# Shorter tail for the last batch: reordered projections, per-row-tile normalisation on the vector engine, and a split final output and store

A Trainium2 kernel in raw Bass, reviewed for correctness before it was run.

## The reference

~~~python
import numpy as np
import jax
import jax.numpy as jnp
def _softmax(x, axis=-1):
    return jax.nn.softmax(x, axis=axis)
def _gelu(x):
    return jax.nn.gelu(x, approximate=True)
def _silu(x):
    return jax.nn.silu(x)
def _sigmoid(x):
    return jax.nn.sigmoid(x)
def _layernorm(x, axis=-1, eps=1e-05):
    m = jnp.mean(x, axis=axis, keepdims=True)
    v = jnp.var(x, axis=axis, keepdims=True)
    return (x - m) / jnp.sqrt(v + eps)
def _scatter_add(tgt, idx, src, axis=0):
    return tgt.at[idx].add(src)
def _segment_sum(src, seg, n):
    return jax.ops.segment_sum(src, seg, n)
kernel_name = 'mk_adj_resnorm_d1_adj_r2_c05e53'
def setup_inputs(seed: int=0):
    np.random.seed(seed)
    _w = jnp.asarray
    def _rec_inputs():
        import jax
        import jax.numpy as jnp
        _gk = jax.random.key(seed)
        x = -0.0004039 + 1 * jax.random.normal(jax.random.fold_in(_gk, 1), (32, 256, 384), jnp.float32)
        _a = jax.random.bernoulli(jax.random.fold_in(_gk, 2), 0.03125, (32, 256, 256))
        _af = _a.astype(jnp.float32)
        adj = _af
        return (x, adj)
    x, adj = _rec_inputs()
    def _L0_gnn_setup():
        import jax, jax.numpy as jnp
        import numpy as np
        B, L, H = (8, 1024, 384)
        LN_EPS = 1e-12
        key = jax.random.key(seed)
        ks = jax.random.split(key, 10)
        hidden_state = jax.random.normal(ks[0], (B, L, H), dtype=jnp.float32)
        adjacency = jax.random.randint(ks[1], (B, L, L), 0, 2).astype(jnp.float32)
        bound = 1.0 / np.sqrt(H)
        W_left = jax.random.normal(ks[2], (H, H), dtype=jnp.float32) * np.sqrt(2.0 / (H + H))
        b_left = jax.random.uniform(ks[3], (H,), minval=-bound, maxval=bound, dtype=jnp.float32)
        W_self = jax.random.normal(ks[4], (H, H), dtype=jnp.float32) * np.sqrt(2.0 / (H + H))
        b_self = jax.random.uniform(ks[5], (H,), minval=-bound, maxval=bound, dtype=jnp.float32)
        W_right = jax.random.normal(ks[6], (H, H), dtype=jnp.float32) * np.sqrt(2.0 / (H + H))
        b_right = jax.random.uniform(ks[7], (H,), minval=-bound, maxval=bound, dtype=jnp.float32)
        gamma = jnp.ones((H,), dtype=jnp.float32)
        beta = jnp.zeros((H,), dtype=jnp.float32)
        return {'hidden_state': hidden_state, 'adjacency': adjacency, 'W_left': W_left, 'b_left': b_left, 'W_self': W_self, 'b_self': b_self, 'W_right': W_right, 'b_right': b_right, 'gamma': gamma, 'beta': beta}
    _L0_gnn_all = _L0_gnn_setup()
    _L0_gnn_in = {k: v for k, v in _L0_gnn_all.items() if k in ('W_left', 'b_left', 'W_self', 'b_self', 'W_right', 'b_right', 'gamma', 'beta')}
    del _L0_gnn_all
    return {'x': x, 'adj': adj, 'L0_gnn_W_left': _L0_gnn_in['W_left'], 'L0_gnn_b_left': _L0_gnn_in['b_left'], 'L0_gnn_W_self': _L0_gnn_in['W_self'], 'L0_gnn_b_self': _L0_gnn_in['b_self'], 'L0_gnn_W_right': _L0_gnn_in['W_right'], 'L0_gnn_b_right': _L0_gnn_in['b_right'], 'L0_gnn_gamma': _L0_gnn_in['gamma'], 'L0_gnn_beta': _L0_gnn_in['beta']}
def reference(x, adj, L0_gnn_W_left, L0_gnn_b_left, L0_gnn_W_self, L0_gnn_b_self, L0_gnn_W_right, L0_gnn_b_right, L0_gnn_gamma, L0_gnn_beta):
    import jax
    import jax.numpy as jnp
    def _L0_gnn_ref(hidden_state, adjacency, W_left, b_left, W_self, b_self, W_right, b_right, gamma, beta):
        import jax, jax.numpy as jnp
        import numpy as np
        B, L, H = (8, 1024, 384)
        LN_EPS = 1e-12
        h = hidden_state
        d = h.shape[-1]
        n = h.shape[1]
        u = jnp.einsum('bld,bmd->blm', h, h) / jnp.sqrt(jnp.asarray(d, h.dtype))
        p = jax.nn.softmax(u, axis=-1)
        delta = p * adjacency
        attn = delta / (jnp.sum(delta, axis=2, keepdims=True) + 1e-10)
        h_left = jnp.einsum('bld,ed->ble', h, W_left) + b_left
        h_self = jnp.einsum('bld,ed->ble', h, W_self) + b_self
        h_right = jnp.einsum('bld,ed->ble', h, W_right) + b_right
        i = jnp.arange(n)[:, None]
        j = jnp.arange(n)[None, :]
        attn_left = jnp.where(j > i, attn, 0.0)
        attn_right = jnp.where(j < i, attn, 0.0)
        diag_a = jnp.diagonal(attn, axis1=1, axis2=2)
        ctx = jnp.einsum('blm,bmd->bld', attn_left, h_left) + diag_a[..., None] * h_self + jnp.einsum('blm,bmd->bld', attn_right, h_right)
        mu = jnp.mean(ctx, axis=-1, keepdims=True)
        var = jnp.mean(jnp.square(ctx - mu), axis=-1, keepdims=True)
        o = (ctx - mu) / jnp.sqrt(var + LN_EPS) * gamma + beta
        return jax.nn.relu(o)
    x = _layernorm(x + _L0_gnn_ref(x, adj, L0_gnn_W_left, L0_gnn_b_left, L0_gnn_W_self, L0_gnn_b_self, L0_gnn_W_right, L0_gnn_b_right, L0_gnn_gamma, L0_gnn_beta), axis=-1)
    return x
_drawn_inputs = setup_inputs
def setup_inputs(seed=0):
    import zlib
    import numpy as np
    out = dict(_drawn_inputs(seed))
    spreads = {'L0_gnn_gamma': (1.0, 0.2), 'L0_gnn_beta': (0.0, 0.1)}
    factors = {'L0_gnn_b_self': 8.0}
    for name, (base, spread) in spreads.items():
        noise = np.random.default_rng([zlib.crc32(name.encode()), seed]).standard_normal(out[name].shape)
        drawn = base * np.exp(spread * noise) if base else spread * noise
        out[name] = jnp.asarray(drawn.astype(out[name].dtype))
    for name, factor in factors.items():
        out[name] = (out[name] * factor).astype(out[name].dtype)
    return out
~~~

## The kernel before

This version passed the check below.

~~~python
from contextlib import ExitStack
import concourse.bass as bass
from concourse import mybir
P = 128
UNROLL = 4
F32 = mybir.dt.float32
F32R = mybir.dt.float32r
ALU = mybir.AluOpType
ACT = mybir.ActivationFunctionType
AX = mybir.AxisListType.X
LN1_EPS = 1e-12
LN2_EPS = 1e-5
SUM_EPS = 1e-10
class Batch:
    def __init__(self, turn, u):
        self.turn, self.u = turn, u
        self.b = UNROLL * turn + u if isinstance(turn, int) else None
    def plus(self, d):
        return Batch(self.turn, self.u + d)
    def exists(self, batches):
        return self.b is None or 0 <= self.b < batches
    def n(self, per, c=0):
        return self.turn * (UNROLL * per) + (self.u * per + c)
    def slot(self, ring):
        return self.u % ring
    def loads(self, ring, c=0):
        return self.turn * (16 * UNROLL // ring) + 16 * (self.u // ring + c)
def every_batch(eng, batches, one):
    turns = batches // UNROLL
    for u in range(UNROLL):
        one(Batch(0, u))
    with eng.Fori(1, turns - 1) as turn:
        for u in range(UNROLL):
            one(Batch(turn, u))
    for u in range(UNROLL):
        one(Batch(turns - 1, u))
def gnn_resnorm(nc, x, x_t, adj, wt_left, b_left, wt_self, b_self, wt_right, b_right, gamma, beta, out):
    BATCHES, L, H = x.shape
    T = L // P
    C = H // P
    assert T == 2 and C == 3 and BATCHES % UNROLL == 0
    SCALE = 1.0 / float(H) ** 0.5
    LEFT, RIGHT, SELF = range(3)
    WARM_UP = 16
    GROUPS = [(LEFT, 0), (RIGHT, 0), (LEFT, 1), (RIGHT, 1), (SELF, 0), (SELF, 1)]
    NG, NSPLIT, PBANKS = 6, 4, 4
    BANK = 512
    ONE = H
    HE = H + 2
    R = 32
    Q = P // R
    FULL, MASK_LEFT, MASK_RIGHT = range(3)
    ATTEND = [
        [(MASK_LEFT, 0, 0), (MASK_RIGHT, 0, 1), (FULL, 1, 2)],
        [(FULL, 2, 1), (MASK_LEFT, 1, 2), (MASK_RIGHT, 1, 3)],
    ]
    with ExitStack() as ctx:
        def sb(name, shape, dt=F32):
            return ctx.enter_context(nc.sbuf_tensor(name, shape, dt))
        def psum(name, shape):
            return ctx.enter_context(nc.psum_tensor(name, shape, F32))
        def sem(name):
            return ctx.enter_context(nc.semaphore(name))
        ident = sb("ident", [P, P])
        zeros = sb("zeros", [P, HE], F32R)
        minus_half = sb("minus_half", [P, 2 * T])
        w_raw = [sb(f"w_raw{w}", [P, C, H]) for w in range(3)]
        w_hi = [sb(f"w_hi{w}", [P, C, H], F32R) for w in range(3)]
        w_lo = [sb(f"w_lo{w}", [P, C, H], F32R) for w in range(3)]
        bias = [sb(f"bias{w}", [P, HE]) for w in range(3)]
        gamma_sb = sb("gamma_sb", [P, H])
        beta_sb = sb("beta_sb", [P, H])
        x_sb = [sb(f"x_sb{i}", [P, T, H]) for i in range(UNROLL)]
        xt_sb = [sb(f"xt_sb{i}", [P, C, L]) for i in range(UNROLL)]
        adj_sb = [sb(f"adj_sb{i}", [P, T, L]) for i in range(UNROLL)]
        xt_hi = [sb(f"xt_hi{i}", [P, C, L], F32R) for i in range(UNROLL)]
        xt_lo = [sb(f"xt_lo{i}", [P, C, L], F32R) for i in range(UNROLL)]
        z_sum = [sb(f"z_sum{i}", [P, T]) for i in range(2)]
        diag = [sb(f"diag{i}", [P, T]) for i in range(2)]
        y_sb = [sb(f"y_sb{i}", [P, T, H]) for i in range(2)]
        out_sb = [sb(f"out_sb{i}", [P, T, H]) for i in range(2)]
        row_max = sb("row_max", [P, T])
        neg_max = sb("neg_max", [P, T])
        delta = sb("delta", [P, T, L])
        on_diag = sb("on_diag", [P, T, P])
        turned = sb("turned", [P, Q * T * T * R])
        dt_raw = sb("dt_raw", [P, Q, T * T, R])
        dt_full = sb("dt_full", [P, 2, T * T, P], F32R)
        dt_left = sb("dt_left", [P, 2, T, P], F32R)
        dt_right = sb("dt_right", [P, 2, T, P], F32R)
        proj_hi = sb("proj_hi", [P, NSPLIT, HE], F32R)
        proj_lo = sb("proj_lo", [P, NSPLIT, HE], F32R)
        stats1 = sb("stats1", [P, T, 6])
        stats2 = sb("stats2", [P, T, 6])
        moments = sb("moments", [P, 2 * T, 2])
        denom = sb("denom", [P, T])
        eps = sb("eps", [P, 2 * T])
        var_eps = sb("var_eps", [P, 2 * T])
        rstd = [sb(f"rstd{i}", [P, 2 * T]) for i in range(2)]
        shift = [sb(f"shift{i}", [P, 2 * T]) for i in range(2)]
        normed = sb("normed", [P, T, H])
        scaled = sb("scaled", [P, T, H])
        shifted = sb("shifted", [P, T, H])
        ps_scores = psum("ps_scores", [P, T, L])
        ps_warm = psum("ps_warm", [P, P])
        ps_proj = [psum(f"ps_proj{i}", [P, BANK]) for i in range(PBANKS)]
        ps_ctx = psum("ps_ctx", [P, T, BANK])
        x_loaded = [sem(f"x_loaded{i}") for i in range(UNROLL)]
        xt_loaded = [sem(f"xt_loaded{i}") for i in range(UNROLL)]
        adj_loaded = [sem(f"adj_loaded{i}") for i in range(UNROLL)]
        w_loaded = [sem(f"w_loaded{w}") for w in range(3)]
        biases_loaded = sem("biases_loaded")
        vectors_loaded = sem("vectors_loaded")
        stored = [sem(f"stored{i}") for i in range(2)]
        ident_zeroed = sem("ident_zeroed")
        ident_ready = sem("ident_ready")
        minus_half_ready = sem("minus_half_ready")
        zeros_ready = sem("zeros_ready")
        ones_ready = sem("ones_ready")
        moments_ready = sem("moments_ready")
        w_hi_ready = sem("w_hi_ready")
        w_lo_ready = [sem(f"w_lo_ready{w}") for w in range(3)]
        banks_opened = sem("banks_opened")
        scores_ready = sem("scores_ready")
        turned_ready = sem("turned_ready")
        turned_stored = sem("turned_stored")
        dt_loaded = sem("dt_loaded")
        proj_ready = sem("proj_ready")
        ctx_ready = sem("ctx_ready")
        xt_hi_ready = sem("xt_hi_ready")
        neg_max_ready = sem("neg_max_ready")
        exp_ready = sem("exp_ready")
        dt_hi_ready = sem("dt_hi_ready")
        proj_hi_ready = sem("proj_hi_ready")
        proj_seeded = sem("proj_seeded")
        ctx_seeded = sem("ctx_seeded")
        normed_ready = sem("normed_ready")
        out_ready = sem("out_ready")
        xt_lo_ready = sem("xt_lo_ready")
        row_max_ready = sem("row_max_ready")
        delta_ready = sem("delta_ready")
        diag_ready = sem("diag_ready")
        dt_lo_ready = sem("dt_lo_ready")
        proj_lo_ready = sem("proj_lo_ready")
        stats1_ready = sem("stats1_ready")
        moments1_ready = sem("moments1_ready")
        denom_ready = sem("denom_ready")
        eps_ready = sem("eps_ready")
        var_eps_ready = sem("var_eps_ready")
        shift_ready = sem("shift_ready")
        y_ready = sem("y_ready")
        stats2_ready = sem("stats2_ready")
        moments2_ready = sem("moments2_ready")
        triangles_ready = sem("triangles_ready")
        rstd_ready = sem("rstd_ready")
        scaled_ready = [sem(f"scaled_ready{t}") for t in range(T)]
        shifted_ready = [sem(f"shifted_ready{t}") for t in range(T)]
        x_rows = x.rearrange("b (t p) h -> b p t h", p=P)
        xt_rows = x_t.rearrange("b (c p) l -> b p c l", p=P)
        adj_rows = adj.rearrange("b (t p) m -> b p t m", p=P)
        out_rows = out.rearrange("b (t p) h -> b p t h", p=P)
        def bank(at, g):
            assert UNROLL * NG % PBANKS == 0
            return (at.u * NG + g) % PBANKS
        dt_dram = nc.dram_tensor("dt_dram", [P, Q * T * T * R], F32, kind="Internal")
        dt_rows = dt_dram.rearrange("(a c) (q e) -> q c a e", c=R, q=Q)
        block = ctx.enter_context(nc.Block())
        @block.sync
        def _(sp):
            def load(b, slot):
                sp.dma_start(xt_sb[slot][:], xt_rows[b]).then_inc(xt_loaded[slot], 16)
                sp.dma_start(x_sb[slot][:], x_rows[b]).then_inc(x_loaded[slot], 16)
                sp.dma_start(adj_sb[slot][:], adj_rows[b]).then_inc(adj_loaded[slot], 16)
            def turn(at):
                sp.wait_ge(turned_ready, at.n(1, 1))
                sp.dma_start(dt_dram[:], turned[:]).then_inc(turned_stored, 16)
                sp.wait_ge(turned_stored, at.n(16, 16))
                for q in range(Q):
                    sp.dma_start(dt_raw[q * R:(q + 1) * R].rearrange("p a k r -> p a (k r)"), dt_rows[q]).then_inc(dt_loaded, 16)
            sp.dma_start(xt_sb[0][:], xt_rows[0]).then_inc(xt_loaded[0], 16)
            biases = (b_left, b_right, b_self)
            for w, wt in ((LEFT, wt_left), (RIGHT, wt_right), (SELF, wt_self)):
                sp.dma_start(w_raw[w][:], wt.rearrange("(c p) e -> p c e", p=P)).then_inc(w_loaded[w], 16)
                if w == LEFT:
                    for v in range(3):
                        sp.dma_start(bias[v][:, 0:H], biases[v].partition_broadcast(P)).then_inc(biases_loaded, 16)
                    sp.dma_start(adj_sb[0][:], adj_rows[0]).then_inc(adj_loaded[0], 16)
                    sp.dma_start(xt_sb[1][:], xt_rows[1]).then_inc(xt_loaded[1], 16)
            for to, vector in ((gamma_sb, gamma), (beta_sb, beta)):
                sp.dma_start(to[:], vector.partition_broadcast(P)).then_inc(vectors_loaded, 16)
            sp.dma_start(adj_sb[1][:], adj_rows[1]).then_inc(adj_loaded[1], 16)
            for b in range(2):
                sp.dma_start(x_sb[b][:], x_rows[b]).then_inc(x_loaded[b], 16)
            turn(Batch(0, 0))
            for b in range(2, UNROLL):
                load(b, b)
            def store(at):
                sp.wait_ge(out_ready, at.n(T, T))
                sp.dma_start(out_rows[at.n(1)], out_sb[at.slot(2)][:]).then_inc(stored[at.slot(2)], 16)
            def one(at):
                ahead, behind, nxt = at.plus(2), at.plus(-2), at.plus(1)
                if behind.exists(BATCHES):
                    if ahead.exists(BATCHES):
                        sp.wait_ge(y_ready, behind.n(T, T))
                        load(ahead.n(1), ahead.slot(UNROLL))
                if nxt.exists(BATCHES):
                    turn(nxt)
                if behind.exists(BATCHES):
                    store(behind)
            every_batch(sp, BATCHES, one)
            end = Batch(BATCHES // UNROLL, 0)
            store(end.plus(-2))
            store(end.plus(-1))
            for s in stored:
                sp.wait_ge(s, 16 * (BATCHES // 2))
        @block.tensor
        def _(pe):
            def product(to, pairs, seeded):
                passes = [(s[i], m[j]) for s, m in pairs for i, j in ((0, 0), (0, 1), (1, 0))]
                for k, (stationary, moving) in enumerate(passes):
                    mm = nc.tensor.matmul(to, stationary, moving, start=(k == 0 and not seeded),
                                          stop=(k == len(passes) - 1), skip_group_check=seeded)
                return mm
            def xt(at, c, a, b):
                par = at.slot(UNROLL)
                return xt_hi[par][:, c, a:b], xt_lo[par][:, c, a:b]
            def scores(at):
                pe.wait_ge(xt_lo_ready, at.n(1, 1))
                if at.b != 0:
                    pe.wait_ge(delta_ready, at.n(1, 0))
                for t in range(T):
                    mm = product(ps_scores[:, t, :], [(xt(at, c, t * P, (t + 1) * P), xt(at, c, 0, L)) for c in range(C)], False)
                mm.then_inc(scores_ready, 1)
            def project(at, g):
                w, t = GROUPS[g]
                if at.b == 0 and t == 0:
                    pe.wait_ge(w_lo_ready[w], 1)
                pe.wait_ge(proj_seeded, at.n(NG, g + 1))
                product(ps_proj[bank(at, g)][:, 0:H],
                        [(xt(at, c, t * P, (t + 1) * P), (w_hi[w][:, c, :], w_lo[w][:, c, :])) for c in range(C)],
                        True).then_inc(proj_ready, 1)
            def attend(at, t):
                if t == 0:
                    pe.wait_ge(triangles_ready, at.n(2 * T, 2 * T))
                pe.wait_ge(ctx_seeded, at.n(T, t + 1))
                from_ = (dt_full, dt_left, dt_right)
                for which, blk, g in ATTEND[t]:
                    pe.wait_ge(proj_lo_ready, at.n(NSPLIT, g + 1))
                    hi, lo = (from_[which][:, half, blk, :] for half in range(2))
                    m_hi, m_lo = proj_hi[:, g, :], proj_lo[:, g, :]
                    for s, m in ((hi, m_hi), (hi, m_lo), (lo, m_hi)):
                        mm = nc.tensor.matmul(ps_ctx[:, t, 0:HE], s, m, start=False, stop=True, skip_group_check=True)
                mm.then_inc(ctx_ready, 1)
            pe.wait_ge(zeros_ready, 1)
            for to in (*(p[:, 0:HE] for p in ps_proj), *(ps_ctx[:, t, 0:HE] for t in range(T))):
                mm = nc.tensor.matmul(to, zeros[:, 0:P], zeros[:], start=True, stop=True)
            mm.then_inc(banks_opened, 1)
            pe.wait_ge(ident_ready, 1)
            for _ in range(WARM_UP):
                nc.tensor.transpose(ps_warm[:], ident[:], ident[:])
            first = Batch(0, 0)
            scores(first)
            def one(at):
                nxt = at.plus(1)
                project(at, 0)
                project(at, 1)
                if nxt.exists(BATCHES):
                    scores(nxt)
                for g in range(2, NG):
                    project(at, g)
                for t in range(T):
                    attend(at, t)
            every_batch(pe, BATCHES, one)
        @block.scalar
        def _(act):
            def split_xt(at):
                act.wait_ge(xt_loaded[at.slot(UNROLL)], at.loads(UNROLL, 1))
                nc.scalar.activation(xt_hi[at.slot(UNROLL)][:], xt_sb[at.slot(UNROLL)][:], ACT.Copy).then_inc(xt_hi_ready, 1)
            def exps(at):
                act.wait_ge(row_max_ready, at.n(1, 1))
                nc.scalar.activation(neg_max[:], row_max[:], ACT.Copy, scale=-SCALE).then_inc(neg_max_ready, 1)
                act.wait_ge(neg_max_ready, at.n(1, 1))
                for t in range(T):
                    nc.scalar.activation(ps_scores[:, t, :], ps_scores[:, t, :], ACT.Exp, bias=neg_max[:, t:t + 1],
                                         scale=SCALE, accum_out=z_sum[at.slot(2)][:, t:t + 1]).then_inc(exp_ready, 1)
            def seed_proj(at, g):
                w, _ = GROUPS[g]
                if g >= PBANKS:
                    act.wait_ge(proj_lo_ready, at.n(NSPLIT, g - PBANKS + 1))
                elif at.b != 0 and g + 2 < NSPLIT:
                    act.wait_ge(proj_lo_ready, at.n(NSPLIT, g + 2 + 1 - NSPLIT))
                elif at.b != 0:
                    act.wait_ge(ctx_seeded, at.n(T, g + 2 + 1 - NSPLIT - T))
                to = HE if w == SELF else H
                nc.scalar.activation(ps_proj[bank(at, g)][:, 0:to], bias[w][:, 0:to], ACT.Copy).then_inc(proj_seeded, 1)
            def split_proj(at, g):
                act.wait_ge(proj_ready, at.n(NG, g + 1))
                nc.scalar.activation(proj_hi[:, g, 0:H], ps_proj[bank(at, g)][:, 0:H], ACT.Copy).then_inc(proj_hi_ready, 1)
            def split_delta(at):
                act.wait_ge(dt_loaded, at.n(64, 64))
                nc.scalar.activation(dt_full[:, 0, :, :].rearrange("p k (a r) -> p k a r", a=Q),
                                     dt_raw[:].rearrange("p a k r -> p k a r"), ACT.Copy).then_inc(dt_hi_ready, 1)
            def seed_ctx(at, t):
                act.wait_ge(proj_ready, at.n(NG, NSPLIT + t + 1))
                if t == 0:
                    act.wait_ge(diag_ready, at.n(T, T))
                nc.scalar.activation(ps_ctx[:, t, 0:HE], ps_proj[bank(at, NSPLIT + t)][:, 0:HE], ACT.Copy,
                                     scale=diag[at.slot(2)][:, t:t + 1]).then_inc(ctx_seeded, 1)
            def normalise(at):
                act.wait_ge(shift_ready, at.n(1, 1))
                for t in range(T):
                    nc.scalar.activation(normed[:, t, :], ps_ctx[:, t, 0:H], ACT.Identity, bias=shift[at.slot(2)][:, t:t + 1],
                                         scale=rstd[at.slot(2)][:, t:t + 1]).then_inc(normed_ready, 1)
            def outputs(at):
                nxt = at.plus(1).slot(2)
                act.wait_ge(shift_ready, at.n(1, 2))
                if at.plus(-2).exists(BATCHES):
                    act.wait_ge(stored[at.slot(2)], at.loads(2, 0))
                for t in range(T):
                    nc.scalar.activation(out_sb[at.slot(2)][:, t, :], y_sb[at.slot(2)][:, t, :], ACT.Identity,
                                         bias=shift[nxt][:, T + t:T + t + 1], scale=rstd[nxt][:, T + t:T + t + 1]
                                         ).then_inc(out_ready, 1)
            first = Batch(0, 0)
            split_xt(first)
            act.wait_ge(banks_opened, 1)
            act.wait_ge(ones_ready, 1)
            act.wait_ge(w_loaded[LEFT], 16)
            nc.scalar.activation(w_hi[LEFT][:], w_raw[LEFT][:], ACT.Copy).then_inc(w_hi_ready, 1)
            act.wait_ge(biases_loaded, 3 * 16)
            for g in range(PBANKS):
                seed_proj(first, g)
            for w in (RIGHT, SELF):
                act.wait_ge(w_loaded[w], 16)
                nc.scalar.activation(w_hi[w][:], w_raw[w][:], ACT.Copy).then_inc(w_hi_ready, 1)
            exps(first)
            split_xt(first.plus(1))
            def one(at):
                nxt = at.plus(1)
                before, second, ahead = at.plus(-1), at.plus(-2), at.plus(2)
                split_proj(at, 0)
                split_delta(at)
                if before.exists(BATCHES):
                    normalise(before)
                split_proj(at, 1)
                seed_proj(at, 4)
                seed_proj(at, 5)
                if nxt.exists(BATCHES):
                    exps(nxt)
                split_proj(at, 2)
                split_proj(at, 3)
                if nxt.exists(BATCHES):
                    seed_proj(nxt, 0)
                seed_ctx(at, 0)
                if nxt.exists(BATCHES):
                    seed_proj(nxt, 1)
                if ahead.exists(BATCHES):
                    split_xt(ahead)
                seed_ctx(at, 1)
                if nxt.exists(BATCHES):
                    seed_proj(nxt, 2)
                if second.exists(BATCHES):
                    outputs(second)
                if nxt.exists(BATCHES):
                    seed_proj(nxt, 3)
            every_batch(act, BATCHES, one)
            end = Batch(BATCHES // UNROLL, 0)
            normalise(end.plus(-1))
            outputs(end.plus(-2))
            outputs(end.plus(-1))
        @block.vector
        def _(dve):
            def split_xt(at):
                dve.wait_ge(xt_hi_ready, at.n(1, 1))
                nc.vector.tensor_tensor(xt_lo[at.slot(UNROLL)][:], xt_sb[at.slot(UNROLL)][:],
                                        xt_hi[at.slot(UNROLL)][:].bitcast(F32), ALU.subtract).then_inc(xt_lo_ready, 1)
            def maxima(at):
                dve.wait_ge(scores_ready, at.n(1, 1))
                nc.vector.reduce_max(row_max[:], ps_scores[:], AX).then_inc(row_max_ready, 1)
            def deltas(at):
                dve.wait_ge(adj_loaded[at.slot(UNROLL)], at.loads(UNROLL, 1))
                dve.wait_ge(exp_ready, at.n(T, T))
                nc.vector.tensor_tensor(delta[:], ps_scores[:], adj_sb[at.slot(UNROLL)][:], ALU.mult).then_inc(delta_ready, 1)
            def turn(at):
                dve.wait_ge(delta_ready, at.n(1, 1))
                if at.b != 0:
                    dve.wait_ge(turned_stored, at.n(16, 0))
                nc.vector.transpose(turned[:].rearrange("p (q k r) -> p k q r", q=Q, k=T * T),
                                    delta[:].rearrange("p t (h q c) -> p (t h) q c", q=Q, c=R)).then_inc(turned_ready, 1)
            def diagonal(at):
                dve.wait_ge(delta_ready, at.n(1, 1))
                for t in range(T):
                    nc.vector.scalar_tensor_tensor(on_diag[:, t, :], delta[:, t, t * P:(t + 1) * P], 1.0, ident[:],
                                                   ALU.mult, ALU.mult, accum_out=diag[at.slot(2)][:, t:t + 1]
                                                   ).then_inc(diag_ready, 1)
            def split_proj(at, g):
                dve.wait_ge(proj_hi_ready, at.n(NSPLIT, g + 1))
                nc.vector.tensor_tensor(proj_lo[:, g, 0:H], ps_proj[bank(at, g)][:, 0:H],
                                        proj_hi[:, g, 0:H].bitcast(F32), ALU.subtract).then_inc(proj_lo_ready, 1)
            def split_delta(at):
                dve.wait_ge(dt_hi_ready, at.n(1, 1))
                lo, hi = (dt_full[:, half, :, :].rearrange("p k (a r) -> p k a r", a=Q) for half in (1, 0))
                nc.vector.tensor_tensor(lo, dt_raw[:].rearrange("p a k r -> p k a r"), hi.bitcast(F32),
                                        ALU.subtract).then_inc(dt_lo_ready, 1)
            def context_stats(at, t):
                dve.wait_ge(ctx_ready, at.n(T, t + 1))
                nc.vector.bn_stats(stats1[:, t, :], ps_ctx[:, t, 0:H]).then_inc(stats1_ready, 1)
            def norm_variances(at):
                dve.wait_ge(stats1_ready, at.n(T, T))
                nc.vector.scalar_tensor_tensor(denom[:], z_sum[at.slot(2)][:], SUM_EPS, ps_ctx[:, :, ONE], ALU.mult, ALU.add
                                               ).then_inc(denom_ready, 1)
                for t in range(T):
                    nc.vector.bn_aggr(moments[:, t, :], stats1[:, t, :]).then_inc(moments1_ready, 1)
                dve.wait_ge(denom_ready, at.n(1, 1))
                nc.vector.scalar_tensor_tensor(eps[:, 0:T], denom[:], LN1_EPS, denom[:], ALU.mult, ALU.mult
                                               ).then_inc(eps_ready, 1)
            def norm_var_eps(at, moments1, moments2):
                dve.wait_ge(moments1_ready, moments1)
                if moments2 is not None:
                    dve.wait_ge(moments2_ready, moments2)
                dve.wait_ge(eps_ready, moments1_eps(at))
                nc.vector.tensor_tensor(var_eps[:], moments[:, :, 1], eps[:], ALU.add).then_inc(var_eps_ready, 1)
            def moments1_eps(at):
                return at.n(1, 1)
            def norm_shift(at):
                dve.wait_ge(rstd_ready, at.n(1, 1))
                nc.vector.scalar_tensor_tensor(shift[at.slot(2)][:], moments[:, :, 0], -1.0, rstd[at.slot(2)][:], ALU.mult, ALU.mult
                                               ).then_inc(shift_ready, 1)
            def residual(at, t):
                dve.wait_ge(shifted_ready[t], at.n(1, 1))
                if t == 0:
                    dve.wait_ge(x_loaded[at.slot(UNROLL)], at.loads(UNROLL, 1))
                nc.vector.scalar_tensor_tensor(y_sb[at.slot(2)][:, t, :], shifted[:, t, :], 0.0, x_sb[at.slot(UNROLL)][:, t, :],
                                               ALU.max, ALU.add).then_inc(y_ready, 1)
            def residual_stats(at, t):
                dve.wait_ge(y_ready, at.n(T, t + 1))
                nc.vector.bn_stats(stats2[:, t, :], y_sb[at.slot(2)][:, t, :]).then_inc(stats2_ready, 1)
            def residual_moments(at):
                for t in range(T):
                    nc.vector.bn_aggr(moments[:, T + t, :], stats2[:, t, :]).then_inc(moments2_ready, 1)
            def split_weight(w):
                dve.wait_ge(w_hi_ready, w + 1)
                nc.vector.tensor_tensor(w_lo[w][:], w_raw[w][:], w_hi[w][:].bitcast(F32), ALU.subtract
                                        ).then_inc(w_lo_ready[w], 1)
            nc.vector.memset(zeros[:].bitcast(F32), 0.0).then_inc(zeros_ready, 1)
            nc.vector.memset(bias[SELF][:, ONE:ONE + 1], 1.0)
            nc.vector.memset(bias[SELF][:, ONE + 1:HE], 0.0).then_inc(ones_ready, 1)
            nc.vector.memset(proj_hi[:, :, ONE:ONE + 1].bitcast(F32), 1.0)
            nc.vector.memset(proj_hi[:, :, ONE + 1:HE].bitcast(F32), 0.0)
            nc.vector.memset(proj_lo[:, :, ONE:HE].bitcast(F32), 0.0)
            nc.vector.memset(eps[:], LN2_EPS)
            nc.vector.memset(moments[:], 1.0).then_inc(moments_ready, 1)
            first = Batch(0, 0)
            split_xt(first)
            split_weight(LEFT)
            split_weight(RIGHT)
            maxima(first)
            dve.wait_ge(moments_ready, 1)
            deltas(first)
            turn(first)
            dve.wait_ge(ident_ready, 1)
            diagonal(first)
            split_xt(first.plus(1))
            def one(at):
                before, second = at.plus(-1), at.plus(-2)
                nxt, ahead = at.plus(1), at.plus(2)
                if before.exists(BATCHES):
                    context_stats(before, 1)
                    norm_variances(before)
                    norm_var_eps(before, before.n(T, T), second.n(T, T) if second.exists(BATCHES) else None)
                split_proj(at, 0)
                if before.exists(BATCHES):
                    norm_shift(before)
                split_delta(at)
                split_proj(at, 1)
                if nxt.exists(BATCHES):
                    maxima(nxt)
                if before.exists(BATCHES):
                    residual(before, 0)
                    residual_stats(before, 0)
                if nxt.exists(BATCHES):
                    deltas(nxt)
                    turn(nxt)
                split_proj(at, 2)
                split_proj(at, 3)
                if nxt.exists(BATCHES):
                    diagonal(nxt)
                if before.exists(BATCHES):
                    residual(before, 1)
                    residual_stats(before, 1)
                if ahead.exists(BATCHES):
                    split_xt(ahead)
                if before.exists(BATCHES):
                    dve.wait_ge(stats2_ready, before.n(T, T))
                context_stats(at, 0)
                if before.exists(BATCHES):
                    residual_moments(before)
            every_batch(dve, BATCHES, one)
            end = Batch(BATCHES // UNROLL, 0)
            before, second = end.plus(-1), end.plus(-2)
            context_stats(before, 1)
            norm_variances(before)
            norm_var_eps(before, before.n(T, T), second.n(T, T))
            norm_shift(before)
            for t in range(T):
                residual(before, t)
                residual_stats(before, t)
            dve.wait_ge(stats2_ready, before.n(T, T))
            residual_moments(before)
            dve.wait_ge(moments2_ready, before.n(T, T))
            nc.vector.tensor_tensor(var_eps[:], moments[:, :, 1], eps[:], ALU.add).then_inc(var_eps_ready, 1)
            norm_shift(end)
        @block.gpsimd
        def _(pool):
            nc.gpsimd.memset(ident[:], 0.0).then_inc(ident_zeroed, 1)
            nc.gpsimd.memset(minus_half[:], -0.5).then_inc(minus_half_ready, 1)
            pool.wait_ge(ident_zeroed, 1)
            nc.gpsimd.affine_select(out=ident[:], in_=ident[:], compare_op=ALU.not_equal, fill=1.0, base=0,
                                    pattern=[[-1, P]], channel_multiplier=1).then_inc(ident_ready, 1)
            pool.wait_ge(minus_half_ready, 1)
            pool.wait_ge(w_hi_ready, SELF + 1)
            nc.gpsimd.tensor_tensor(w_lo[SELF][:], w_raw[SELF][:], w_hi[SELF][:].bitcast(F32), ALU.subtract
                                    ).then_inc(w_lo_ready[SELF], 1)
            pool.wait_ge(vectors_loaded, 2 * 16)
            def triangles(at):
                for t in range(T):
                    for to, sign in ((dt_left, 1), (dt_right, -1)):
                        nc.gpsimd.affine_select(out=to[:, :, t, :], in_=dt_full[:, :, (T + 1) * t, :].bitcast(F32), compare_op=ALU.is_gt,
                                                fill=0.0, base=0, pattern=[[0, 2], [-sign, P]], channel_multiplier=sign
                                                ).then_inc(triangles_ready, 1)
            def power(at):
                pool.wait_ge(var_eps_ready, at.n(1, 1))
                nc.gpsimd.tensor_tensor(rstd[at.slot(2)][:], var_eps[:], minus_half[:], ALU.pow).then_inc(rstd_ready, 1)
            def gamma_of(at, t):
                pool.wait_ge(normed_ready, at.n(T, t + 1))
                nc.gpsimd.tensor_tensor(scaled[:, t, :], normed[:, t, :], gamma_sb[:], ALU.mult).then_inc(scaled_ready[t], 1)
            def beta_of(at, t):
                pool.wait_ge(scaled_ready[t], at.n(1, 1))
                nc.gpsimd.tensor_tensor(shifted[:, t, :], scaled[:, t, :], beta_sb[:], ALU.add).then_inc(shifted_ready[t], 1)
            def one(at):
                before = at.plus(-1)
                if before.exists(BATCHES):
                    power(before)
                    gamma_of(before, 0)
                    beta_of(before, 0)
                pool.wait_ge(dt_lo_ready, at.n(1, 1))
                if before.exists(BATCHES):
                    gamma_of(before, 1)
                triangles(at)
                if before.exists(BATCHES):
                    beta_of(before, 1)
            every_batch(pool, BATCHES, one)
            end = Batch(BATCHES // UNROLL, 0)
            power(end.plus(-1))
            for t in range(T):
                gamma_of(end.plus(-1), t)
                beta_of(end.plus(-1), t)
            pool.wait_ge(out_ready, end.plus(-2).n(T, T))
            power(end)
_INS = ["x", "x_t", "adj", "L0_gnn_W_left", "L0_gnn_b_left", "L0_gnn_W_self", "L0_gnn_b_self", "L0_gnn_W_right",
        "L0_gnn_b_right", "L0_gnn_gamma", "L0_gnn_beta"]
def kernel(**inputs):
    import numpy as _np
    import concourse.bacc as _bacc
    from concourse import mybir as _mybir
    from concourse.bass_utils import run_bass_kernel_spmd as _run
    nc = _bacc.Bacc("TRN2", target_bir_lowering=False, num_devices=1)
    arrays, args = {}, []
    for name in _INS:
        a = _np.asarray(inputs["x" if name == "x_t" else name])
        a = _np.ascontiguousarray(a.swapaxes(-1, -2) if "_W_" in name or name == "x_t" else a)
        arrays[f"in_{name}"] = a
        args.append(nc.dram_tensor(f"in_{name}", a.shape, _mybir.dt.from_np(a.dtype), kind="ExternalInput").ap())
    shape = arrays["in_x"].shape
    out = nc.dram_tensor("out_dram", shape, _mybir.dt.float32, kind="ExternalOutput").ap()
    gnn_resnorm(nc, *args, out)
    r = _run(nc, [arrays], core_ids=[0])
    return r.results[0]["out_dram"]
~~~

## The change

The last batch has no following work to hide its latency, so the change gives it its own schedule. The tensor engine runs the first self projection before projection 3, so that row tile 0 can be attended and normalised while row tile 1 is still being computed. The epilogue then does centring, gamma, beta, residual and both variances per row tile on the vector engine, with single-column powers on GpSimd in place of the round trips through the scalar engine and GpSimd. The final affine of row tile 1 is shared between the scalar and vector engines, and the two row tiles are stored separately.

~~~diff
--- before.py
+++ after.py
@@ -43,8 +43,9 @@
     LEFT, RIGHT, SELF = range(3)
     WARM_UP = 16
     GROUPS = [(LEFT, 0), (RIGHT, 0), (LEFT, 1), (RIGHT, 1), (SELF, 0), (SELF, 1)]
     NG, NSPLIT, PBANKS = 6, 4, 4
+    LAST_ORDER = [0, 1, 2, 4, 3, 5]
     BANK = 512
     ONE = H
     HE = H + 2
     R = 32
@@ -149,8 +150,17 @@
         var_eps_ready = sem("var_eps_ready")
         shift_ready = sem("shift_ready")
         y_ready = sem("y_ready")
         stats2_ready = sem("stats2_ready")
+        last_denom_ready = sem("last_denom_ready")
+        last_moments_ready = sem("last_moments_ready")
+        last_eps_ready = sem("last_eps_ready")
+        last_scaled_ready = sem("last_scaled_ready")
+        last_shifted_ready = sem("last_shifted_ready")
+        last_var_ready = sem("last_var_ready")
+        last_rstd_ready = sem("last_rstd_ready")
+        last_shift_ready = sem("last_shift_ready")
+        last_half_ready = sem("last_half_ready")
         moments2_ready = sem("moments2_ready")
         triangles_ready = sem("triangles_ready")
         rstd_ready = sem("rstd_ready")
         scaled_ready = [sem(f"scaled_ready{t}") for t in range(T)]
@@ -163,8 +173,12 @@
             assert UNROLL * NG % PBANKS == 0
             return (at.u * NG + g) % PBANKS
         dt_dram = nc.dram_tensor("dt_dram", [P, Q * T * T * R], F32, kind="Internal")
         dt_rows = dt_dram.rearrange("(a c) (q e) -> q c a e", c=R, q=Q)
+        def last(at):
+            return at.b == BATCHES - 1
+        def order(at):
+            return LAST_ORDER if last(at) else list(range(NG))
         block = ctx.enter_context(nc.Block())
         @block.sync
         def _(sp):
             def load(b, slot):
@@ -209,11 +223,16 @@
                     store(behind)
             every_batch(sp, BATCHES, one)
             end = Batch(BATCHES // UNROLL, 0)
             store(end.plus(-2))
-            store(end.plus(-1))
-            for s in stored:
-                sp.wait_ge(s, 16 * (BATCHES // 2))
+            final = end.plus(-1)
+            for t in range(T):
+                sp.wait_ge(out_ready, final.n(T, t + 1))
+                if t == T - 1:
+                    sp.wait_ge(last_half_ready, 1)
+                sp.dma_start(out_rows[BATCHES - 1][:, t, :], out_sb[final.slot(2)][:, t, :]).then_inc(stored[final.slot(2)], 16)
+            for i in range(2):
+                sp.wait_ge(stored[i], 16 * (BATCHES // 2 + (T - 1 if i == final.slot(2) else 0)))
         @block.tensor
         def _(pe):
             def product(to, pairs, seeded):
                 passes = [(s[i], m[j]) for s, m in pairs for i, j in ((0, 0), (0, 1), (1, 0))]
@@ -261,16 +280,17 @@
             first = Batch(0, 0)
             scores(first)
             def one(at):
                 nxt = at.plus(1)
-                project(at, 0)
-                project(at, 1)
-                if nxt.exists(BATCHES):
-                    scores(nxt)
-                for g in range(2, NG):
+                for i, g in enumerate(order(at)):
                     project(at, g)
-                for t in range(T):
-                    attend(at, t)
+                    if i == 1 and nxt.exists(BATCHES):
+                        scores(nxt)
+                    if i == 3 and last(at):
+                        attend(at, 0)
+                if not last(at):
+                    attend(at, 0)
+                attend(at, 1)
             every_batch(pe, BATCHES, one)
         @block.scalar
         def _(act):
             def split_xt(at):
@@ -293,16 +313,16 @@
                     act.wait_ge(ctx_seeded, at.n(T, g + 2 + 1 - NSPLIT - T))
                 to = HE if w == SELF else H
                 nc.scalar.activation(ps_proj[bank(at, g)][:, 0:to], bias[w][:, 0:to], ACT.Copy).then_inc(proj_seeded, 1)
             def split_proj(at, g):
-                act.wait_ge(proj_ready, at.n(NG, g + 1))
+                act.wait_ge(proj_ready, at.n(NG, order(at).index(g) + 1))
                 nc.scalar.activation(proj_hi[:, g, 0:H], ps_proj[bank(at, g)][:, 0:H], ACT.Copy).then_inc(proj_hi_ready, 1)
             def split_delta(at):
                 act.wait_ge(dt_loaded, at.n(64, 64))
                 nc.scalar.activation(dt_full[:, 0, :, :].rearrange("p k (a r) -> p k a r", a=Q),
                                      dt_raw[:].rearrange("p a k r -> p k a r"), ACT.Copy).then_inc(dt_hi_ready, 1)
             def seed_ctx(at, t):
-                act.wait_ge(proj_ready, at.n(NG, NSPLIT + t + 1))
+                act.wait_ge(proj_ready, at.n(NG, order(at).index(NSPLIT + t) + 1))
                 if t == 0:
                     act.wait_ge(diag_ready, at.n(T, T))
                 nc.scalar.activation(ps_ctx[:, t, 0:HE], ps_proj[bank(at, NSPLIT + t)][:, 0:HE], ACT.Copy,
                                      scale=diag[at.slot(2)][:, t:t + 1]).then_inc(ctx_seeded, 1)
@@ -346,12 +366,15 @@
                 seed_proj(at, 5)
                 if nxt.exists(BATCHES):
                     exps(nxt)
                 split_proj(at, 2)
+                if last(at):
+                    seed_ctx(at, 0)
                 split_proj(at, 3)
                 if nxt.exists(BATCHES):
                     seed_proj(nxt, 0)
-                seed_ctx(at, 0)
+                if not last(at):
+                    seed_ctx(at, 0)
                 if nxt.exists(BATCHES):
                     seed_proj(nxt, 1)
                 if ahead.exists(BATCHES):
                     split_xt(ahead)
@@ -363,11 +386,17 @@
                 if nxt.exists(BATCHES):
                     seed_proj(nxt, 3)
             every_batch(act, BATCHES, one)
             end = Batch(BATCHES // UNROLL, 0)
-            normalise(end.plus(-1))
             outputs(end.plus(-2))
-            outputs(end.plus(-1))
+            final = end.plus(-1)
+            y, to = y_sb[final.slot(2)], out_sb[final.slot(2)]
+            rs, sh = rstd[end.slot(2)], shift[end.slot(2)]
+            act.wait_ge(stored[final.slot(2)], final.loads(2, 0))
+            for t, h in ((0, 0), (1, H // 2)):
+                act.wait_ge(last_shift_ready, t + 1)
+                nc.scalar.activation(to[:, t, h:H], y[:, t, h:H], ACT.Identity, bias=sh[:, T + t:T + t + 1],
+                                     scale=rs[:, T + t:T + t + 1]).then_inc(out_ready, 1)
         @block.vector
         def _(dve):
             def split_xt(at):
                 dve.wait_ge(xt_hi_ready, at.n(1, 1))
@@ -480,9 +509,10 @@
                 if nxt.exists(BATCHES):
                     deltas(nxt)
                     turn(nxt)
                 split_proj(at, 2)
-                split_proj(at, 3)
+                if not last(at):
+                    split_proj(at, 3)
                 if nxt.exists(BATCHES):
                     diagonal(nxt)
                 if before.exists(BATCHES):
                     residual(before, 1)
@@ -495,21 +525,64 @@
                 if before.exists(BATCHES):
                     residual_moments(before)
             every_batch(dve, BATCHES, one)
             end = Batch(BATCHES // UNROLL, 0)
-            before, second = end.plus(-1), end.plus(-2)
-            context_stats(before, 1)
-            norm_variances(before)
-            norm_var_eps(before, before.n(T, T), second.n(T, T))
-            norm_shift(before)
-            for t in range(T):
-                residual(before, t)
-                residual_stats(before, t)
-            dve.wait_ge(stats2_ready, before.n(T, T))
-            residual_moments(before)
-            dve.wait_ge(moments2_ready, before.n(T, T))
+            final, second = end.plus(-1), end.plus(-2)
+            own, nxt = final.slot(2), end.slot(2)
+            def last_variance(t):
+                dve.wait_ge(stats1_ready, final.n(T, t + 1))
+                nc.vector.scalar_tensor_tensor(denom[:, t:t + 1], z_sum[own][:, t:t + 1], SUM_EPS, ps_ctx[:, t, ONE:ONE + 1],
+                                               ALU.mult, ALU.add).then_inc(last_denom_ready, 1)
+                nc.vector.bn_aggr(moments[:, t, :], stats1[:, t, :]).then_inc(last_moments_ready, 1)
+                dve.wait_ge(last_denom_ready, t + 1)
+                nc.vector.scalar_tensor_tensor(eps[:, t:t + 1], denom[:, t:t + 1], LN1_EPS, denom[:, t:t + 1], ALU.mult, ALU.mult
+                                               ).then_inc(last_eps_ready, 1)
+                dve.wait_ge(last_moments_ready, t + 1)
+                dve.wait_ge(last_eps_ready, t + 1)
+            def last_centre(t):
+                nc.vector.scalar_tensor_tensor(scaled[:, t, :], ps_ctx[:, t, 0:H], moments[:, t, 0:1], gamma_sb[:],
+                                               ALU.subtract, ALU.mult).then_inc(last_scaled_ready, 1)
+            def last_residual(t):
+                dve.wait_ge(last_scaled_ready, t + 1)
+                nc.vector.scalar_tensor_tensor(shifted[:, t, :], scaled[:, t, :], rstd[own][:, t:t + 1], beta_sb[:],
+                                               ALU.mult, ALU.add).then_inc(last_shifted_ready, 1)
+                dve.wait_ge(last_shifted_ready, t + 1)
+                nc.vector.scalar_tensor_tensor(y_sb[own][:, t, :], shifted[:, t, :], 0.0, x_sb[final.slot(UNROLL)][:, t, :],
+                                               ALU.max, ALU.add).then_inc(y_ready, 1)
+                residual_stats(final, t)
+                dve.wait_ge(stats2_ready, final.n(T, t + 1))
+                nc.vector.bn_aggr(moments[:, T + t, :], stats2[:, t, :]).then_inc(moments2_ready, 1)
+                dve.wait_ge(moments2_ready, final.n(T, t + 1))
+                last_var_eps(T + t)
+            def last_var_eps(k):
+                nc.vector.tensor_tensor(var_eps[:, k:k + 1], moments[:, k, 1:2], eps[:, k:k + 1], ALU.add).then_inc(last_var_ready, 1)
+            def last_shift(t):
+                k = T + t
+                nc.vector.scalar_tensor_tensor(shift[nxt][:, k:k + 1], moments[:, k, 0:1], -1.0, rstd[nxt][:, k:k + 1],
+                                               ALU.mult, ALU.mult).then_inc(last_shift_ready, 1)
+            last_variance(0)
+            dve.wait_ge(moments2_ready, second.n(T, T))
             nc.vector.tensor_tensor(var_eps[:], moments[:, :, 1], eps[:], ALU.add).then_inc(var_eps_ready, 1)
-            norm_shift(end)
+            dve.wait_ge(vectors_loaded, 2 * 16)
+            last_centre(0)
+            split_proj(final, 3)
+            norm_shift(final)
+            dve.wait_ge(x_loaded[final.slot(UNROLL)], final.loads(UNROLL, 1))
+            last_residual(0)
+            context_stats(final, 1)
+            last_variance(1)
+            last_var_eps(1)
+            last_centre(1)
+            dve.wait_ge(last_rstd_ready, 1)
+            last_shift(0)
+            dve.wait_ge(last_rstd_ready, 2)
+            last_residual(1)
+            dve.wait_ge(last_rstd_ready, 3)
+            last_shift(1)
+            dve.wait_ge(stored[own], final.loads(2, 0))
+            dve.wait_ge(last_shift_ready, 2)
+            nc.vector.tensor_scalar(out_sb[own][:, 1, 0:H // 2], y_sb[own][:, 1, 0:H // 2], rstd[nxt][:, T + 1:T + 2],
+                                    shift[nxt][:, T + 1:T + 2], ALU.mult, ALU.add).then_inc(last_half_ready, 1)
         @block.gpsimd
         def _(pool):
             nc.gpsimd.memset(ident[:], 0.0).then_inc(ident_zeroed, 1)
             nc.gpsimd.memset(minus_half[:], -0.5).then_inc(minus_half_ready, 1)
@@ -550,13 +623,11 @@
                     beta_of(before, 1)
             every_batch(pool, BATCHES, one)
             end = Batch(BATCHES // UNROLL, 0)
             power(end.plus(-1))
-            for t in range(T):
-                gamma_of(end.plus(-1), t)
-                beta_of(end.plus(-1), t)
-            pool.wait_ge(out_ready, end.plus(-2).n(T, T))
-            power(end)
+            for i, (to, k) in enumerate(((rstd[0], T), (rstd[1], 1), (rstd[0], T + 1))):
+                pool.wait_ge(last_var_ready, i + 1)
+                nc.gpsimd.tensor_tensor(to[:, k:k + 1], var_eps[:, k:k + 1], minus_half[:, k:k + 1], ALU.pow).then_inc(last_rstd_ready, 1)
 _INS = ["x", "x_t", "adj", "L0_gnn_W_left", "L0_gnn_b_left", "L0_gnn_W_self", "L0_gnn_b_self", "L0_gnn_W_right",
         "L0_gnn_b_right", "L0_gnn_gamma", "L0_gnn_beta"]
 def kernel(**inputs):
     import numpy as _np
~~~

## The check

The check is the build for the chip, then a run in the instruction-level simulator with its race detector on. The run must end, and the outputs must be finite and agree with the reference within bounds. The ways it can end:

A. it passes
B. a data race: two accesses to the same memory (SBUF, PSUM or DRAM) that nothing orders, a PSUM bank conflict among them
C. a semaphore race: a wait that different increments can meet, or an increment or clear that is not ordered with a wait and can change what the wait sees
D. deadlock or hang: instructions wait on each other for ever, whether the build finds the cycle, the simulator stops, or the run times out
E. NaN or inf turns up in an output or on the way
F. wrong values: finite, but they differ from the reference by more than the check allows
G. a read of memory that was never written or still holds another tile's data, or an access out of bounds
H. the build refuses the kernel: no space, an operand or instruction that the hardware rules do not allow, or a check of the builder such as low-precision accumulation
I. the chip stops the program with an error

## The review, before the run

The input has 32 batches in 8 turns. The last batch is 31, with `final.slot(2)` = 1, `final.slot(UNROLL)` = 3 and `end.slot(2)` = 0. In the symbolic loop `at.b` is None, so `last(at)` is false and the steady state is unchanged.

**Reordered projections: safe.**
- `LAST_ORDER.index` gives `proj_ready` counts 1, 2, 3, 5 for groups 0 to 3 and 4, 6 for the two self groups. These match the PE order 0, 1, 2, 4, 3, 5.
- Seeds arrive in order 0 to 5, so group 4 waits for 5 and group 3 for 4.
- For u=3 the banks are 2, 3, 0, 1, 2, 3. Seeds 4 and 5 still wait for `proj_lo_ready` of groups 0 and 1.
- `attend(at, 0)` needs only groups 0 to 2, all split in the DVE loop. `attend(at, 1)` gets group 3 from the epilogue.
- ACT does `seed_ctx(at, 0)` before `split_proj(at, 3)`, so there is no cycle.

**Counts: safe.**
- `out_ready` reaches 62, then 63 and 64.
- `stored[1]` reaches 15·16 + 32 = 272, which is what SP waits for. `final.loads(2, 0)` is 240, batch 29's store.
- `x_loaded[3]` is 128 and `moments2_ready` is 62 for batch 30.
- `last_var_ready` rises for columns 2, 1, 3. Pool raises the same columns in that order.

**Vector-engine dependencies: safe.** Each read after write in `last_variance`, `last_residual` and `last_shift` has a wait. The Trainium skill ("VectorE: DVE Perf Modes") says program order alone is not enough there. `var_eps` is rewritten only after `rstd_ready` 32. `scaled` is free after both `shifted_ready` waits of batch 30, and `shifted` after the `y_ready` waits of batch 30 in `residual_stats`.

**Numerics and operands: safe.** (ctx − mean)·gamma·rstd + beta equals the old affine. Column 1 of the first full `var_eps` is stale but finite, and is recomputed. Shapes and pointer scalars are ordinary.

**Buffers shared with batch 29's output: not safe.** In trip 31 ACT runs `split_proj(at, 3)`, then `seed_ctx(at, 1)`, then `outputs(second)` with second = 29. That call reads `y_sb[1][:, t, :]`, and through `nxt` = 0 it reads `rstd[0][:, T + t]` and `shift[0][:, T + t]`.

The old tail ordered later writers behind this. The old `residual` waited for `shifted_ready`, which came from Pool after ACT's `normalise(end.plus(-1))`, which followed `outputs(29)`. The old last power had `pool.wait_ge(out_ready, end.plus(-2).n(T, T))`. The change removes both.

In the new tail, the latest ACT event DVE has seen before `last_residual(0)` is `proj_hi_ready` for `split_proj(final, 3)`. That precedes `outputs(29)` on ACT. The other waits are `vectors_loaded`, `rstd_ready`, `x_loaded` and DVE's own semaphores, none of which covers it. So the following are unordered against ACT's reads:
- DVE's write of `y_sb[own][:, 0, :]` in `last_residual(0)`.
- Pool's write of `rstd[0]` column 2, which waits only for `last_var_ready` 1.
- DVE's write of `shift[nxt]` column 2. `context_stats(final, 1)` proves only that `seed_ctx(31, 1)` finished, and `outputs(29)` comes after it.
- The row-tile-1 writes of `y_sb[1]`, `rstd[0]` and `shift[0]`, for the same reason.

The one wait that would cover all of this, `dve.wait_ge(stored[own], final.loads(2, 0))`, stands after all of these writes and protects only `out_sb`.

The window is real. After `split_proj(31, 3)` ACT must wait for the nine matmuls of `project(at, 5)` and then run `seed_ctx`. DVE needs one split, a four-column shift and one 384-wide operation before it writes y. Both take on the order of a microsecond, so y of batch 29 may be overwritten before it is read. Wrong numbers would follow, but the race detector should speak first.

The least trusted place is `last_residual(0)` writing `y_sb[own]`.

Chances: A 5%, B 87%, C 2%, D 1%, E 0.5%, F 3%, G 0.5%, H 1%, I 0%.

Forecast: B

## The result

The version failed with a data race.

~~~text
RaceCondition: Single-core race (core 0)
WRITE(y_sb1) without proper synchronization with prior op READ(y_sb1) which is Activation instruction #668, but this WRITE is only synchronized with Activation instructions through #666.
Prior Instruction I-2360 : ACT Activation wait:S[stored1]>=224 out=[dt.float32@out_sb1_set:[[768, 128], [1, 384]]] in=[dt.float32@y_sb1_set:[[768, 128], [1, 384]], dt.float32@shift0_set+2:[[4, 128], [1, 1]], dt.float32@rstd0_set+2:[[4, 128], [1, 1]], 0] func=ActivationFunctionType.Identity  update:S[out_ready]++1
Current Instruction I-3079 : DVE TensorScalarPtr wait:S[last_shifted_ready]>=1 out=[dt.float32@y_sb1_set:[[768, 128], [1, 384]]] in=[dt.float32@shifted_set:[[768, 128], [1, 384]], 0, dt.float32@x_sb3_set:[[768, 128], [1, 384]]] op0=AluOpType.max reverse0=False op1=AluOpType.add reverse1=False apply_transpose=False is_tensor_scalar_addr=False is_scalar_tensor_tensor=True is_tensor_tensor_scan=False negate_second_output=False  update:S[y_ready]++1
  Fil
~~~

## The repair

A later version passed the same check. Against the failing version:

~~~diff
--- before.py
+++ after.py
@@ -368,6 +368,7 @@
                     exps(nxt)
                 split_proj(at, 2)
                 if last(at):
+                    outputs(second)
                     seed_ctx(at, 0)
                 split_proj(at, 3)
                 if nxt.exists(BATCHES):
@@ -381,7 +382,7 @@
                 seed_ctx(at, 1)
                 if nxt.exists(BATCHES):
                     seed_proj(nxt, 2)
-                if second.exists(BATCHES):
+                if second.exists(BATCHES) and not last(at):
                     outputs(second)
                 if nxt.exists(BATCHES):
                     seed_proj(nxt, 3)
@@ -567,6 +568,7 @@
             split_proj(final, 3)
             norm_shift(final)
             dve.wait_ge(x_loaded[final.slot(UNROLL)], final.loads(UNROLL, 1))
+            dve.wait_ge(out_ready, final.n(T, -T))
             last_residual(0)
             context_stats(final, 1)
             last_variance(1)
~~~

## Which parts matter

Each of these was run through the same check:

- only the part of the repair at lines 371 to 371 (from `seed_ctx(at, 0)`) of the failing version: failed with a data race ("RaceCondition: Single-core race (core 0) / WRITE(out_sb1) without proper synchronization with prior op READ(out_sb1) that updates stored1 to 240, but this WRITE only waited on stored1 >= 224. The prior op is SDMA packets on HWDGE queue of SP (qSPDynamicHW) engines 0,1,2,3,4,5,6,7,8,9,10,11,12,13,14,15 (#293 on engine 0). / Prior Instruction I-296 :  SP DMACopy wait:S[out_ready]>=60 out=[dt.float32@out_dram_set+2850816:[[384, 128], [49152, 2], [1, 384]]] in=[dt.float32@out_sb1_set:[[768, 128], [384, 2], [1, 384]]] queue=qSPDynamicHW mode=Copy oob_is_err=T")
- only the part of the repair at lines 384 to 384 (from `if second.exists(BATCHES):`) of the failing version: deadlocked ("DeadlockException: Deadlock detected! / simulate(): machine quiescent with 5 timeline(s) still parked — deadlock: /   core 0 I-300: parked on SemWait { wait: SyncWait { sync_type: semaphore, id: 144, ant_name: Some("out_ready"), wait_mode: sem_ge_imm, wait_value: Some(63), wait_reg: None }, receive_overhead_ns: 0 }")
- only the part of the repair at lines 570 to 570 (from `last_residual(0)`) of the failing version: passed the check

## Why

**The fault.** The new tail of the last batch writes buffers that the scalar engine may still be reading for batch 29. There are 32 batches in 8 turns of 4, so the last batch is 31. Batches 29 and 31 share `y_sb[1]`.

In trip 31 the scalar engine runs `split_proj(at, 3)`, then `seed_ctx(at, 1)`, then `outputs(second)` with second = 29. The tool's prior instruction is the first row tile of that call:
- It reads `y_sb1` together with `shift0` and `rstd0` at offset 2.
- Its wait `S[stored1]>=224` equals `at.loads(2, 0)` for turn 7, u = 1, which is 7·32 + 0.

The current instruction is the `y_sb[own]` write in `last_residual(0)`, recognised by `S[last_shifted_ready]>=1`.

Before that write, the latest scalar-engine event the vector engine has waited for is `proj_hi_ready` in `split_proj(final, 3)`. The message puts the synchronisation at #666 and the read at #668. That fits the code order: #666 is the split, #667 is `seed_ctx(at, 1)`, #668 is the first half of `outputs(29)`.

The old tail had this order as a by-product. `residual(before, t)` waited for `shifted_ready`. That came from GpSimd after `normed_ready`, and so from `normalise(end.plus(-1))`, which follows `outputs(29)` in scalar-engine order. The change does the normalisation on the vector engine and drops that detour. It also drops Pool's `pool.wait_ge(out_ready, end.plus(-2).n(T, T))`. The new vector-engine wait that would imply the same order, `dve.wait_ge(stored[own], final.loads(2, 0))`, stands after the `y_sb`, `shift` and power steps.

**What removes it.** The single line `dve.wait_ge(out_ready, final.n(T, -T))` passed the check alone. With `final` at turn 8, u = −1, its value is 8·8 + (−2 − 2) = 60. Thirty batches, 0 to 29, each raise `out_ready` twice, so 60 means both halves of `outputs(29)` are done.

It stands before `last_residual(0)`, so it covers every later vector-engine write to `y_sb[1]` and to `shift[0]` columns 2 and 3. It also covers GpSimd's writes to `rstd[0]` columns 2 and 3. Those wait for `last_var_ready` 1 and 3, both raised after the new wait. It is a true ordering and not a silencing of the check.

**The other two parts.** They are the two halves of moving `outputs(second)` earlier in the last trip, and neither works alone.
- Line 371 alone runs `outputs(29)` twice. The first call brings `out_ready` to 60, so SP starts the store of batch 29. The second call then rewrites `out_sb1` having waited only for `stored1` 224, while that store raises it to 240.
- Line 384 alone drops `outputs(29)`. Then `out_ready` ends at 62: 58 from batches 0 to 28, two from batch 30, two from the final activations. In SP's code order `store(29)` needs 60 and `store(30)` needs 62. Both pass on other batches' counts. The first half of the final store needs 63 and parks, as the tool shows.

**What is not settled.** The two moving lines together, without the wait, were not run. By the code they would also put `outputs(29)` before `split_proj(31, 3)`, whose semaphore the vector engine awaits, so the pair might suffice alone. How much time the move saves is not shown. The tool stopped at `y_sb1`, so the same hazards on `rstd0` and `shift0` are read from the code and were not reported.

## On a chip

Yes, it could: if the vector engine ran ahead, rows of batch 29's output would be computed from batch 31's `y_sb[1]`, or from overwritten `rstd[0]` and `shift[0]` columns, and come out wrong without an error. This rests on the code and on the Trainium skill's "Trainium Architecture — The Big Picture", which says the engines run their own streams and are ordered only through semaphores; how often the timing would hit is not shown.

## The review in hindsight

The review was right, and named the exact write. The deciding step was to ask which scalar-engine event the vector engine had last seen: "the latest ACT event DVE has seen before `last_residual(0)` is `proj_hi_ready` for `split_proj(final, 3)`. That precedes `outputs(29)` on ACT." The tool's #666 against #668 says the same. It also found what the deleted code had ordered, through `shifted_ready` and the removed `out_ready` wait, and saw that the `stored[own]` wait comes too late.

One weak point: "The window is real" rests on an estimate that both paths take "on the order of a microsecond", which nothing shown measures. The forecast did not need it, since the missing order was enough.

## What to carry to other kernels

When a stage is moved to another engine, list every order that the old detour gave as a by-product, and check each reused buffer against its last reader on the engine that was bypassed. A wait protects what its own engine runs after it, and what other engines run behind semaphores raised after it, so it must stand before the first overwrite; here a wait that implied the needed event stood after the writes to `y_sb`. Waits on a shared counter also assume that every call happens exactly once: moving a call takes both the insertion and the deletion, and one without the other gave a race or a hang.
